# A change to a kernel

A Trainium2 kernel in Tile for eight cores. Each change is traced through the code before it is run; then its result is given, and at the end why.

## The inputs

From the reference program:

~~~python
kernel_name = 'mk_prb_d1_jaxref_r8_add70f'
~~~

The reference program's inputs, by name, type and shape, before any split over the cores:

~~~text
L0_attn_hidden_states: bfloat16 [4, 1024, 128]
L0_attn_W_q: bfloat16 [128, 128]
L0_attn_W_k: bfloat16 [128, 128]
L0_attn_W_v: bfloat16 [128, 128]
L0_attn_W_b: bfloat16 [128, 4]
L0_attn_conv_w_q: bfloat16 [128, 4]
L0_attn_conv_w_k: bfloat16 [128, 4]
L0_attn_conv_w_v: bfloat16 [128, 4]
L0_attn_fir_short_w: bfloat16 [4, 32, 3]
L0_attn_fir_long_w: bfloat16 [4, 32, 31]
L0_attn_W_fuse1: bfloat16 [512, 256]
L0_attn_b_fuse1: bfloat16 [256]
L0_attn_W_fuse2: bfloat16 [256, 16]
L0_attn_b_fuse2: bfloat16 [16]
L0_attn_others_log_tau: bfloat16 [4]
L0_attn_norm_w: bfloat16 [32]
L0_attn_W_o: bfloat16 [128, 128]
L0_ffn_Wgate: bfloat16 [128, 8]
L0_ffn_bgate: bfloat16 [8]
L0_ffn_W1: bfloat16 [8, 128, 256]
L0_ffn_b1: bfloat16 [8, 256]
L0_ffn_W2: bfloat16 [8, 128, 256]
L0_ffn_b2: bfloat16 [8, 256]
L0_ffn_Wg: bfloat16 [8, 256, 256]
L0_ffn_bg: bfloat16 [8, 256]
L0_ffn_Wl: bfloat16 [8, 256, 256]
L0_ffn_bl: bfloat16 [8, 256]
L0_ffn_W3: bfloat16 [8, 256, 128]
L0_ffn_b3: bfloat16 [8, 128]
~~~

## The kernel

This version passes the check below.

~~~python
import numpy as np
import ml_dtypes
import concourse.bass as bass
import concourse.tile as tile
from concourse import mybir
from concourse.libnrt import PhysicalAddress
from concourse.replica_groups import get_dma_mask_from_physical, logical_to_physical_core_id
BF = mybir.dt.bfloat16
F32 = mybir.dt.float32
ALU = mybir.AluOpType
AF = mybir.ActivationFunctionType
AX = mybir.AxisListType
POOL = mybir.EngineType.Pool
X = "L0_attn_hidden_states"
LEVELS = (2, 4, 8, 16, 32)
DIAG = 4096.0
HALO = 64
N = 512
def input_shard_spec():
    return {X: (("core_a", "core_b"), "hbm", None)}
def _consts():
    i = np.arange(128)
    r, c = i[:, None], i[None, :]
    blocks = {}
    blocks["ident"] = (r == c) * 1.0
    low = (r == c + 1) & (c % 2 == 0)
    blocks["m2l"] = low * 1.0 + (r == c) / DIAG
    blocks["m2u"] = low.T * 1.0 + (r == c) / DIAG
    blocks["dneg"] = (r == c) * -DIAG
    for b in LEVELS[:4]:
        same = (r // (2 * b)) == (c // (2 * b))
        blocks["mu%d" % b] = (same & ((r // b) % 2 == 0) & ((c // b) % 2 == 1)) * 1.0
    blocks["mA"] = (c >= r) * 1.0
    hb = (r // 32) == (c // 32)
    blocks["bo"] = hb * 1.0
    blocks["bo32"] = hb / 32.0
    blocks["rep"] = (r % 32 == c % 32) * 1.0
    blocks["ones"] = np.ones((128, 128))
    blocks["zero"] = np.zeros((128, 128))
    names = list(blocks)
    arr = np.concatenate([blocks[n] for n in names], axis=1).astype(ml_dtypes.bfloat16)
    return names, np.ascontiguousarray(arr)
def _route(arm, rank):
    me = int(arm) % 128
    base = arm.logical - arm.logical % 8
    phys = logical_to_physical_core_id(base + rank, arm.node_id_4)
    pa = PhysicalAddress.from_phys(phys, node_id=arm.node_id_4)
    return dict(pid=pa.pnc, routing_id=pa.rid, dma_engine_mask=get_dma_mask_from_physical(me, phys))
def kernel(tc, ins, outs):
    nc = tc.nc
    V, S, G, PE, SP = nc.vector, nc.scalar, nc.gpsimd, nc.tensor, nc.sync
    I = {k[3:]: v for k, v in ins.items()}
    x = ins[X]
    out = outs[0]
    names, arr = _consts()
    NCONST = arr.shape[1]
    cdram = nc.inline_tensor(arr, name="kconsts")
    from contextlib import ExitStack
    es = ExitStack()
    with es:
        cp = es.enter_context(tc.tile_pool(name="cp", bufs=1))
        wp = es.enter_context(tc.tile_pool(name="wp", bufs=2))
        psA = es.enter_context(tc.tile_pool(name="psA", bufs=4, space=bass.MemoryType.PSUM))
        psF = es.enter_context(tc.tile_pool(name="psF", bufs=3, space=bass.MemoryType.PSUM))
        psO = es.enter_context(tc.tile_pool(name="psO", bufs=1, space=bass.MemoryType.PSUM))
        dp = es.enter_context(tc.tile_pool(name="dp", bufs=1, space=bass.MemoryType.DRAM))
        def ct(name, shape, dt=BF):
            return cp.tile(shape, dt, name=name)
        def pa(dt=F32):
            return psA.tile([128, 512], dt, name="pa", tag="pa")
        def py_():
            return pa()[:, 0:256]
        def pf(dt=F32):
            return psF.tile([128, 512], dt, name="pf", tag="pf")
        x_h = ct("x_h", [HALO, 128])
        x_snd = ct("x_snd", [HALO, 128])
        recvS = ct("recvS", [128, 128])
        recv = ct("recv", [128, 8, 512])
        out_sb = ct("out_sb", [128, 4, 128])
        x_tm = ct("x_tm", [128, 4, 128])
        SP.dma_start(out=x_tm[:], in_=x[0].rearrange("(p t) d -> p t d", t=4))
        S.dma_start(out=x_snd[:], in_=x[0, 512 - HALO:512, :])
        ltau = ct("ltau", [128, 4])
        S.dma_start(out=ltau[:], in_=I["attn_others_log_tau"][:].partition_broadcast(128))
        wz = ct("wz", [128, 512])
        V.memset(wz[:].bitcast(F32), 0.0)
        G.memset(x_h[:].bitcast(F32), 0.0)
        G.memset(recvS[:].bitcast(F32), 0.0)
        G.memset(recv[:, 0:3].bitcast(F32), 0.0)
        V.memset(recv[:, 3:8].bitcast(F32), 0.0)
        ccm = es.enter_context(tc.collective(replica_groups=[list(range(8))], shared_outs=[x_h[:], recvS[:], recv[:]], sems=4))
        semH, semS, semO0, semO1 = ccm.sems
        S.preload_act_table_set("natural_log_exp_and_others")
        po = psO.tile([128, 512], F32, name="po", tag="po")
        for i in range(10):
            PE.matmul(po[:], lhsT=wz[:, 0:128], rhs=wz[:], start=True, stop=True)
        epsb = ct("epsb", [128, 4], F32)
        for i, v in enumerate((1e-5, 2e-6, 1e-6, 0.0)):
            V.memset(epsb[:, i:i + 1], v)
        def rsqrt(dst, src, ei, tmp):
            n = src.shape[0]
            S.activation(tmp, src, AF.Ln, bias=epsb[0:n, ei:ei + 1])
            return S.activation(dst, tmp, AF.Exp, scale=-0.5)
        cb = ct("cb", [128, NCONST])
        idt = ct("idt", [128, 128])
        SP.dma_start(out=idt[:], in_=cdram[:, 0:128])
        C = {n: cb[:, i * 128:(i + 1) * 128] for i, n in enumerate(names)}
        ident = idt[:]
        C["ident"] = ident
        wqkv = ct("wqkv", [128, 3, 128])
        cw = ct("cw", [128, 3, 512])
        ld = ((0, "attn_W_q", "attn_conv_w_q"), (1, "attn_W_k", "attn_conv_w_k"), (2, "attn_W_v", "attn_conv_w_v"))
        for i, w, c in (ld[1], ld[0], ld[2]):
            SP.dma_start(out=wqkv[:, i, :], in_=I[w][:, :])
            SP.dma_start(out=cw[:, i, :], in_=I[c][:, :].rearrange("c j -> (c j)").partition_broadcast(128))
            if i == 1:
                SP.dma_start(out=cb[:], in_=cdram[:, :])
        wb = ct("wb", [128, 4])
        SP.dma_start(out=wb[:], in_=I["attn_W_b"][:, :])
        wgate = ct("wgate", [128, 8])
        SP.dma_start(out=wgate[:], in_=I["ffn_Wgate"][:, :])
        bgate = ct("bgate", [128, 8])
        SP.dma_start(out=bgate[:], in_=I["ffn_bgate"][:].partition_broadcast(128))
        fsw = ct("fsw", [128, 3])
        flw = ct("flw", [128, 31])
        SP.dma_start(out=fsw[:], in_=I["attn_fir_short_w"][:, :, :].rearrange("h c j -> (h c) j"))
        SP.dma_start(out=flw[:], in_=I["attn_fir_long_w"][:, :, :].rearrange("h c j -> (h c) j"))
        W1 = ct("W1", [128, 8, 256])
        W2 = ct("W2", [128, 8, 256])
        Wg = ct("Wg", [128, 8, 2, 256])
        Wl = ct("Wl", [128, 8, 2, 256])
        W3 = ct("W3", [128, 8, 2, 128])
        b3 = ct("b3", [8, 128])
        wf1 = ct("wf1", [128, 4, 256])
        wf2 = ct("wf2", [128, 2, 16])
        bf2 = ct("bf2", [128, 16])
        nw = ct("nw", [128, 1])
        wo = ct("wo", [128, 128])
        brow = ct("brow", [66, 128])
        def load_ffn(lo, hi):
            SP.dma_start(out=W1[:, lo:hi], in_=I["ffn_W1"][lo:hi].rearrange("e h f -> h e f"))
            SP.dma_start(out=W2[:, lo:hi], in_=I["ffn_W2"][lo:hi].rearrange("e h f -> h e f"))
            for Wt, n in ((Wg, "Wg"), (Wl, "Wl"), (W3, "W3")):
                SP.dma_start(out=Wt[:, lo:hi].rearrange("h e k f -> h (e k) f"), in_=I["ffn_" + n][lo:hi].rearrange("e (k h) f -> h (e k) f", h=128))
        for i, n in enumerate(("b1", "b2", "bg", "bl")):
            SP.dma_start(out=brow[16 * i:16 * i + 16, :], in_=I["ffn_" + n][:, :].rearrange("e (k f) -> (e k) f", f=128))
        SP.dma_start(out=brow[64:66, :], in_=I["attn_b_fuse1"][:].rearrange("(k f) -> k f", f=128))
        load_ffn(0, 2)
        SP.dma_start(out=wf1[:], in_=I["attn_W_fuse1"][:, :].rearrange("(k p) f -> p k f", p=128))
        SP.dma_start(out=wf2[:], in_=I["attn_W_fuse2"][:, :].rearrange("(k p) f -> p k f", p=128))
        SP.dma_start(out=bf2[:], in_=I["attn_b_fuse2"][:].partition_broadcast(128))
        load_ffn(2, 5)
        for h in range(4):
            SP.dma_start(out=nw[32 * h:32 * h + 32, :], in_=I["attn_norm_w"][:].rearrange("(c o) -> c o", o=1))
        SP.dma_start(out=wo[:], in_=I["attn_W_o"][:, :])
        SP.dma_start(out=b3[:], in_=I["ffn_b3"][:, :])
        load_ffn(5, 8)
        for arm in tc.SwitchCoreId([POOL], n=128):
            rank = arm.logical % 8
            if rank % 2 == 0:
                ccm.remote_dma(x_h[:], x_snd[:], remote_sem=semH, **_route(arm, rank + 1))
            else:
                src = logical_to_physical_core_id(arm.logical - 1, arm.node_id_4)
                ne = bin(get_dma_mask_from_physical(src, int(arm) % 128)).count("1")
                ccm.wait_inc(semH, ne, acquire=[x_h[:]])
        hp = tc.high_priority(offset=1000000)
        hp.__enter__()
        st = ct("st", [128, 5, 6], F32)
        mv = ct("mv", [128, 5, 2], F32)
        rstd = ct("rstd", [128, 5], F32)
        for t in range(4):
            V.bn_stats(st[:, t], x_tm[:, t, :])
            V.bn_aggr(mv[:, t], st[:, t])
        lnv = ct("lnv", [128, 5], F32)
        lexp = rsqrt(rstd[:, 0:4], mv[:, 0:4, 1], 0, lnv[:, 0:4])
        xn = ct("xn", [128, 5, 128])
        for t in range(4):
            V.tensor_scalar(xn[:, t], x_tm[:, t, :], mv[:, t, 0:1], rstd[:, t:t + 1], ALU.subtract, ALU.mult)
        wf = ct("wf", [128, 3, 4, 128])
        for i in (1, 0, 2):
            G.tensor_mul(wf[:, i], wqkv[:, i, :].unsqueeze(1).to_broadcast([128, 4, 128]),
                         cw[:, i, :].rearrange("p (c j) -> p j c", j=4))
        xnT = ct("xnT", [128, HALO + N])
        xT = ct("xT", [128, N])
        px = pf(BF)
        for t in range(4):
            PE.transpose(px[:, t * 128:(t + 1) * 128], x_tm[:, t], ident)
        with tc.issue_after(lexp.ins):
            S.copy(xT[:].rearrange("d (p t) -> d t p", t=4), px[:].rearrange("d (t p) -> d t p", t=4))
        pn = pa(BF)
        for t in range(4):
            PE.transpose(pn[:, t * 128:(t + 1) * 128], xn[:, t], ident)
        xd = xnT[:, HALO:].rearrange("d (p t) -> d t p", t=4)
        V.tensor_copy(xd[:, 0:2], pn[:, 0:256].rearrange("d (t p) -> d t p", t=2))
        S.copy(xd[:, 2:4], pn[:, 256:512].rearrange("d (t p) -> d t p", t=2))
        for i in range(1):
            PE.matmul(po[:], lhsT=xn[:, 3], rhs=wz[:], start=True, stop=True)
        hst = V.bn_stats(st[0:HALO, 4], x_h[:])
        V.bn_aggr(mv[0:HALO, 4], st[0:HALO, 4])
        hexp = rsqrt(rstd[0:HALO, 4:5], mv[0:HALO, 4:5, 1], 0, lnv[0:HALO, 4:5])
        itau = ct("itau", [128, 4], F32)
        with tc.issue_after(hexp.ins):
            iexp = S.activation(itau[:], ltau[:], AF.Exp, scale=-1.0)
        with tc.issue_after(iexp.ins):
            spre = S.preload_act_table_set("silu_and_others")
        V.tensor_scalar(xn[0:HALO, 4], x_h[:], mv[0:HALO, 4, 0:1], rstd[0:HALO, 4:5], ALU.subtract, ALU.mult)
        xo = xnT[:, HALO:]
        kT = ct("kT", [128, N])
        qT = ct("qT", [128, N])
        VW = 32 + N + 4
        vT = ct("vT", [128, VW])
        def proj_main(i, mk):
            p = mk()
            for j in (3, 2, 1, 0):
                PE.matmul(p[:, 3 - j:], lhsT=wf[:, i, j], rhs=xnT[:, HALO:HALO - 3 + j + N], start=(j == 3), stop=False, skip_group_check=True)
            return p
        def proj_tail(i, p, dst):
            for j in (2, 1, 0):
                PE.matmul(p[:, 0:3 - j], lhsT=wf[:, i, j], rhs=xnT[:, HALO - 3 + j:HALO], start=False, stop=(j == 0), skip_group_check=True)
            return S.activation(dst, p[:], AF.Silu)
        pk = proj_main(1, pa)
        ph = pa(BF)
        PE.transpose(ph[:, 0:HALO], xn[0:HALO, 4], ident[0:HALO, 0:HALO])
        hcp = V.tensor_copy(xnT[:, 0:HALO], ph[:, 0:HALO])
        pq = proj_main(0, pa)
        proj_tail(1, pk, kT[:])
        proj_tail(0, pq, qT[:])
        PE.matmul(po[:], lhsT=C["zero"], rhs=xo, start=True, stop=False, skip_group_check=True)
        def tok(ap, t):
            return ap.rearrange("c (p t) -> c t p", t=4)[:, t, :]
        with tc.issue_after(hcp.ins):
            ftap = ct("ftap", [128, 34])
            V.tensor_copy(ftap[:, 0:31], flw[:])
            V.tensor_copy(ftap[:, 31:34], fsw[:])
            wcol = ct("wcol", [128, 4, 9])
            V.memset(wcol[:], 0.0)
            p = pa()
            ftm = ct("ftm", [128, 4, 34])
            V.tensor_mul(ftm[:], ftap[:].unsqueeze(1).to_broadcast([128, 4, 34]),
                         C["bo"].rearrange("p (h c) -> p h c", c=32)[:, :, 0:1].to_broadcast([128, 4, 34]))
            PE.matmul(p[:, 0:136], lhsT=C["rep"], rhs=ftm[:].rearrange("p h j -> p (h j)"), start=True, stop=True)
            pw = p[:, 0:136].rearrange("p (h j) -> p h j", h=4)
            for k in range(4):
                ks = slice(32 * k, 32 * k + 32)
                n = 8 if k < 3 else 7
                V.tensor_copy(wcol[ks, :, 0:n], pw[ks, :, k:k + 4 * n - 3:4])
                if k < 3:
                    V.tensor_copy(wcol[ks, :, 8:9], pw[ks, :, 31 + k:32 + k])
            wfir = ct("wfir", [128, 36, 32])
            G.tensor_mul(wfir[:], C["rep"][:, 0:32].unsqueeze(1).to_broadcast([128, 36, 32]),
                         wcol[:].rearrange("p h g -> p (h g)").unsqueeze(2).to_broadcast([128, 36, 32]))
        with tc.issue_after(hcp.ins):
            p = pf()
            for t in range(4):
                PE.matmul(p[:, t * 8:(t + 1) * 8], lhsT=tok(xT[:], t), rhs=wgate[:], start=True, stop=True)
            p2 = pf()
            PE.matmul(p2[:, 0:8], lhsT=C["ones"], rhs=wgate[:], start=True, stop=True)
            csg = ct("csg", [128, 8], F32)
            V.tensor_copy(csg[:], p2[:, 0:8])
            bgf = ct("bgf", [128, 8], F32)
            V.tensor_copy(bgf[:], bgate[:])
            gt = ct("gt", [128, 4, 8], F32)
            V.tensor_mul(gt[:], csg[:].unsqueeze(1).to_broadcast([128, 4, 8]), mv[:, 0:4, 0:1].to_broadcast([128, 4, 8]))
            V.tensor_tensor(gt[:], p[:, 0:32].rearrange("p (t e) -> p t e", t=4), gt[:], ALU.subtract)
        def halves(ap, b, which):
            return ap.rearrange("p t (n two b) -> p t n two b", two=2, b=b)[:, :, :, which, :]
        Uo = ct("Uo", [128, 4, 4, 4, 128])
        Yb = ct("Yb", [128, 5, 4, 4, 128])
        def zero_half(ap, b, which):
            f = ap.rearrange("p h t j -> p (h t) j").bitcast(F32)
            return G.memset(halves(f, b // 2, which), 0.0)
        zer = []
        for li, b in enumerate(LEVELS):
            if li < 4:
                zer.append(zero_half(Uo[:, li], b, 0))
                zer.append(zero_half(Yb[:, li], b, 1))
            else:
                zer.append(G.memset(Yb[:, li].bitcast(F32), 0.0))
        for z in zer:
            tc.add_manual_dep(z.ins, hst.ins.name, mybir.DependencyInfo(mybir.DependencyClass.Sync, mybir.DependencyReason.DATA))
        sqk = ct("sqk", [128, N])
        sqq = ct("sqq", [128, N])
        kp = ct("kp", [128, N])
        qn = ct("qn", [128, N])
        I32 = mybir.dt.int32
        def newton(dst, ms, w, nm):
            ni = ct(nm + "i", [128, w], I32)
            ny = ct(nm + "y", [128, w], I32)
            na = ct(nm + "a", [128, w], F32)
            nb = ct(nm + "b", [128, w], F32)
            V.tensor_single_scalar(ni[:], ms.bitcast(I32), 1, ALU.logical_shift_right)
            V.tensor_scalar(ny[:], ni[:], -1.0, 1597463007.0, ALU.mult, ALU.add)
            yc = ny[:].bitcast(F32)
            for k in range(2):
                V.tensor_mul(na[:], yc, yc)
                V.scalar_tensor_tensor(nb[:], na[:], -0.5, ms, ALU.mult, ALU.mult)
                V.scalar_tensor_tensor(dst if k == 1 else yc, nb[:], 1.5, yc, ALU.add, ALU.mult)
        boc = C["bo"].rearrange("p (h c) -> p h c", c=32)[:, :, 0]
        ms = ct("ms", [128, 48], F32)
        th = ct("thb", [128, 16], F32)
        ib = ct("ib", [128, 16], F32)
        pb = pa()
        for t in range(4):
            PE.matmul(pb[:, 4 * t:4 * t + 4], lhsT=xo[:, 128 * t:128 * t + 128], rhs=wb[:], start=True, stop=True)
        with tc.issue_after(spre.ins):
            S.activation(th[:], pb[:, 0:16], AF.Tanh, scale=0.5)
        V.tensor_scalar(th[:], th[:], 0.5, 0.5, ALU.mult, ALU.add)
        V.tensor_scalar(ms[:, 32:48], th[:], 1e-18, None, ALU.max)
        V.reciprocal(ib[:], ms[:, 32:48])
        V.tensor_mul(sqk[:], kT[:], kT[:])
        V.tensor_mul(sqq[:], qT[:], qT[:])
        V.memset(vT[:, 32 + N:], 0.0)
        pv0 = proj_main(2, pf)
        vsilu = proj_tail(2, pv0, vT[:, 32:32 + N])
        p = pf()
        for j in range(4):
            PE.matmul(p[:, 0:32], lhsT=wf[:, 2, j], rhs=xnT[:, HALO - 35 + j:HALO - 3 + j], start=(j == 0), stop=(j == 3))
        with tc.issue_after(vsilu.ins):
            vsilu = S.activation(vT[:, 0:32], p[:, 0:32], AF.Silu)
        ptk = pa(BF)
        for t in range(4):
            PE.transpose(ptk[:, t * 128:(t + 1) * 128], kT[:, t * 128:(t + 1) * 128], ident)
        pss = pa()
        for t in range(4):
            PE.matmul(pss[:, 4 * t:4 * t + 4], lhsT=sqk[:, 128 * t:128 * t + 128], rhs=boc, start=True, stop=True)
        for t in range(4):
            PE.matmul(pss[:, 16 + 4 * t:16 + 4 * t + 4], lhsT=sqq[:, 128 * t:128 * t + 128], rhs=boc, start=True, stop=True)
        bT = ct("bT", [128, 66], F32)
        p = pf(BF)
        PE.transpose(p[:, 0:66], brow[:], ident[0:66, 0:66])
        V.tensor_copy(bT[:], p[:, 0:66])
        hp.__exit__(None, None, None)
        V4 = ct("V4", [128, 4, VW - 4])
        pe4 = pf()
        for h in range(4):
            hs = slice(32 * h, 32 * h + 32)
            p = pf()
            for k in range(4):
                ks = slice(32 * k, 32 * k + 32)
                PE.matmul(p[ks, :], lhsT=ident[hs, hs], rhs=vT[hs, k:k + 512], start=True, stop=True, tile_position=(32 * h, 32 * k))
            S.copy(V4[:, h, 0:512], p[:])
        for h in range(4):
            for k in range(4):
                ks = slice(32 * k, 32 * k + 32)
                PE.matmul(pe4[ks, 32 * h:32 * h + 32], lhsT=ident[:, 32 * h:32 * h + 32], rhs=vT[:, 512 + k:544 + k], start=True, stop=True, tile_position=(0, 32 * k))
        S.copy(V4[:, :, 512:544], pe4[:, 0:128].rearrange("p (h u) -> p h u", h=4))
        fl = ct("fl", [128, N])
        fs = ct("fs", [128, N])
        for dst, gs in ((fs, (8,)), (fl, tuple(range(8)))):
            p = pf()
            for g in gs:
                u = 30 if g == 8 else 2 + 4 * g
                for h in range(4):
                    PE.matmul(p[32 * h:32 * h + 32, :], lhsT=wfir[:, 9 * h + g], rhs=V4[:, h, u:u + N], start=(g == gs[0]), stop=(g == gs[-1]), tile_position=(0, 32 * h), skip_group_check=True)
            S.copy(dst[:], p[:])
        hp = tc.high_priority(offset=1000000)
        hp.__enter__()
        i2 = names.index("m2l")
        pm = {}
        def dneg(h):
            pm[h] = pa()
            PE.matmul(pm[h][:], lhsT=C["dneg"], rhs=ident.unsqueeze(1).to_broadcast([128, 4, 128]), start=True, stop=False, skip_group_check=True)
        V.scalar_tensor_tensor(ms[:, 0:16], pss[:, 0:16], 1e-6, ib[:], ALU.add, ALU.mult)
        V.tensor_scalar(ms[:, 16:32], pss[:, 16:32], 1e-6, None, ALU.add)
        rr = ct("rr", [128, 48])
        newton(rr[:], ms[:], 48, "n1")
        dneg(0)
        dneg(1)
        Kt = ct("Kt", [128, 4, 128])
        B = ct("B", [128, 4, 4, 64])
        V.tensor_mul(Kt[:].rearrange("p t (h d) -> p t h d", h=4), ptk[:].rearrange("p (t h d) -> p t h d", t=4, h=4)[:, 0:4],
                     rr[:, 0:16].rearrange("p (t h) -> p t h", h=4).unsqueeze(3).to_broadcast([128, 4, 4, 32]))
        p = pa(BF)
        for t in range(4):
            PE.transpose(p[:, t * 128:(t + 1) * 128], Kt[:, t], ident)
        kcp = V.tensor_copy(kp[:, 0:256], p[:, 0:256])
        S.copy(kp[:, 256:512], p[:, 256:512])
        rqx = ct("rqx", [128, 16, 32])
        G.tensor_copy(rqx[:], rr[:, 16:32].unsqueeze(2).to_broadcast([128, 16, 32]))
        G.tensor_copy(B[:, :, :, 32:64], Kt[:].rearrange("p t (h d) -> p t h d", h=4))
        sbt = ct("sbt", [128, 16])
        V.tensor_mul(sbt[:], th[:], rr[:, 32:48])
        with tc.issue_after(kcp.ins):
            V.tensor_mul(gt[:], gt[:], rstd[:, 0:4].unsqueeze(2).to_broadcast([128, 4, 8]))
            V.tensor_add(gt[:], gt[:], bgf[:].unsqueeze(1).to_broadcast([128, 4, 8]))
            m8 = ct("m8", [128, 4, 8], F32)
            for t in range(4):
                V.max(m8[:, t], gt[:, t])
            dd = ct("dd", [128, 4], F32)
            V.tensor_tensor(dd[:], m8[:, :, 0], m8[:, :, 1], ALU.subtract)
            with tc.issue_after(spre.ins):
                S.activation(dd[:], dd[:], AF.Tanh, scale=0.5)
            w2 = ct("w2", [128, 4], F32)
            V.tensor_scalar(w2[:], dd[:], -0.5, 0.5, ALU.mult, ALU.add)
            g1 = ct("g1", [128, 4, 8], F32)
            g2 = ct("g2", [128, 4, 8], F32)
            V.tensor_tensor(g1[:], gt[:], m8[:, :, 0:1].to_broadcast([128, 4, 8]), ALU.is_ge)
            V.tensor_tensor(g2[:], gt[:], m8[:, :, 1:2].to_broadcast([128, 4, 8]), ALU.is_ge)
            V.tensor_mul(g1[:], g1[:], dd[:].unsqueeze(2).to_broadcast([128, 4, 8]))
            V.tensor_mul(g2[:], g2[:], w2[:].unsqueeze(2).to_broadcast([128, 4, 8]))
            comb = ct("comb", [128, 4, 8])
            V.tensor_add(comb[:], g1[:], g2[:])
        TTT = ct("TTT", [128, 4, 1024])
        def Tv(h, w):
            return TTT[:, h, 512 * w:512 * w + 512].rearrange("p (t j) -> p t j", t=4)
        nM = ct("nM", [128, 4, 4, 128])
        AT = ct("AT", [128, 4, 4, 128])
        def bct(ap):
            return ap.unsqueeze(1).to_broadcast([128, 4, ap.shape[-1]])
        def mask_half(ap, b, which):
            m = ap.rearrange("p (n two b) -> p n two b", two=2, b=b)[:, :, which, :]
            return m.unsqueeze(1).to_broadcast([128, 4, 128 // (2 * b), b])
        m2lu = cb[:, i2 * 128:(i2 + 2) * 128]
        for g in range(2):
            for h in (2 * g, 2 * g + 1):
                if h not in pm:
                    dneg(h)
            for t in range(4):
                ts = slice(128 * t, 128 * t + 128)
                for h in (2 * g, 2 * g + 1):
                    hs = slice(32 * h, 32 * h + 32)
                    PE.matmul(pm[h][:, ts], lhsT=kp[hs, ts], rhs=kp[hs, ts], start=False, stop=True, skip_group_check=True)
            for h in (2 * g, 2 * g + 1):
                S.activation(nM[:, h].rearrange("p t j -> p (t j)"), pm[h][:], AF.Copy, scale=-1.0)
                V.tensor_mul(TTT[:, h, 0:1024].rearrange("p (w t j) -> p w t j", w=2, t=4),
                             nM[:, h].unsqueeze(1).to_broadcast([128, 2, 4, 128]),
                             m2lu.rearrange("p (w j) -> p w j", w=2).unsqueeze(2).to_broadcast([128, 2, 4, 128]))
                V.tensor_mul(halves(Uo[:, 0, h], 2, 1), halves(nM[:, h], 2, 1), mask_half(C["mu2"], 2, 1))
        for li, b in enumerate(LEVELS[:4]):
            if li >= 1:
                for h in range(4):
                    G.tensor_mul(halves(Uo[:, li, h], b, 1), halves(nM[:, h], b, 1), mask_half(C["mu%d" % b], b, 1))
        p = pf(BF)
        for t in range(4):
            PE.transpose(p[:, t * 128:(t + 1) * 128], vT[:, 32 + t * 128:32 + (t + 1) * 128], ident)
        with tc.issue_after(kcp.ins):
            V.tensor_mul(B[:, :, :, 0:32], p[:].rearrange("p (t h d) -> p t h d", t=4, h=4)[:, 0:4],
                         sbt[:].rearrange("p (t h) -> p t h", h=4).unsqueeze(3).to_broadcast([128, 4, 4, 32]))
        p = pf()
        for t in range(4):
            PE.matmul(p[:, t * 128:(t + 1) * 128], lhsT=rqx[:, 4 * t:4 * t + 4].rearrange("p h c -> p (h c)"), rhs=ident, start=True, stop=True)
        with tc.issue_after(kcp.ins):
            V.tensor_mul(qn[:], qT[:], p[:])
        combT = ct("combT", [8, N])
        p = pf(BF)
        for t in range(4):
            PE.transpose(p[0:8, t * 128:(t + 1) * 128], comb[:, t], ident)
        S.copy(combT[:].rearrange("e (p t) -> e t p", t=4), p[0:8, :].rearrange("e (t p) -> e t p", t=4))
        cdr = dp.tile([8, N], BF, name="cdr")
        SP.dma_start(out=cdr[:, :], in_=combT[:])
        cbc = ct("cbc", [128, 8, N])
        SP.dma_start(out=cbc[:], in_=cdr[:, :].partition_broadcast(128))
        hp.__exit__(None, None, None)
        def bias(i, e, f):
            c = 16 * i + 2 * e + f
            return bT[:, c:c + 1]
        zz = {}
        ss = {}
        def pick(late):
            return pa() if late else pf()
        def ffn_x(e, late=False):
            z = wp.tile([128, 2, N], BF, name="z", bufs=3)
            zz[e] = z
            for f in range(2):
                fsl = slice(f * 128, (f + 1) * 128)
                p1 = pick(late)
                PE.matmul(p1[:], lhsT=W1[:, e, fsl], rhs=xo, start=True, stop=True)
                x1 = wp.tile([128, N], BF, name="x1", bufs=3)
                S.activation(x1[:], p1[:], AF.Identity, bias=bias(0, e, f))
                p2 = pick(late)
                PE.matmul(p2[:], lhsT=W2[:, e, fsl], rhs=xo, start=True, stop=True)
                if e >= EZ or f == 1:
                    x2 = wp.tile([128, N], BF, name="x2", bufs=3)
                    S.activation(x2[:], p2[:], AF.Identity, bias=bias(1, e, f))
                    (V if e >= EZ else G).tensor_mul(z[:, f], x1[:], x2[:])
                else:
                    V.scalar_tensor_tensor(z[:, f], p2[:], bias(1, e, f), x1[:], ALU.add, ALU.mult)
        def ffn_g(e, after, late=False):
            z = zz[e]
            for f in range(2):
                fsl = slice(f * 128, (f + 1) * 128)
                p1 = pf()
                for k in range(2):
                    PE.matmul(p1[:], lhsT=Wg[:, e, k, fsl], rhs=z[:, k], start=(k == 0), stop=(k == 1))
                sg = wp.tile([128, N], BF, name="sg")
                with tc.issue_after(after.ins):
                    act = S.activation(sg[:], p1[:], AF.Silu, bias=bias(2, e, f))
                sc = wp.tile([128, N], BF, name="sc", bufs=4)
                (V if e == 7 else G).tensor_mul(sc[:], sg[:], cbc[:, e])
                ss[e, f] = sc
            return act
        def ffn_l(e, late=False):
            z = zz[e]
            oo = wp.tile([128, 2, N], BF, name="oo")
            for f in range(2):
                fsl = slice(f * 128, (f + 1) * 128)
                p2 = pick(late)
                for k in range(2):
                    PE.matmul(p2[:], lhsT=Wl[:, e, k, fsl], rhs=z[:, k], start=(k == 0), stop=(k == 1))
                if 2 <= e < 7 or (e == 7 and f == 0):
                    lb = wp.tile([128, N], BF, name="lb")
                    S.activation(lb[:], p2[:], AF.Identity, bias=bias(3, e, f))
                    V.tensor_mul(oo[:, f], lb[:], ss[e, f][:])
                else:
                    V.scalar_tensor_tensor(oo[:, f], p2[:], bias(3, e, f), ss[e, f][:], ALU.add, ALU.mult)
            if e == 7:
                zz["oo"] = oo
                return
            for t in range(4):
                for f in range(2):
                    PE.matmul(po[:, t * 128:(t + 1) * 128], lhsT=tok(oo[:, f], t), rhs=W3[:, e, f], start=False, stop=False, skip_group_check=True)
        EA, EB, EZ = 3, 5, 3
        ffn_x(0)
        for t in range(4):
            PE.matmul(po[:, t * 128:(t + 1) * 128], lhsT=tok(combT[:], t), rhs=b3[:], start=False, stop=False, skip_group_check=True)
        for h in range(4):
            hs = slice(32 * h, 32 * h + 32)
            p = pf()
            for t in range(4):
                ts = slice(128 * t, 128 * t + 128)
                PE.matmul(p[:, ts], lhsT=kp[hs, ts], rhs=qn[hs, ts], start=True, stop=True)
            ATr = wp.tile([128, N], BF, name="ATr", bufs=4)
            S.copy(ATr[:], p[:])
            G.tensor_mul(AT[:, h], ATr[:].rearrange("p (t j) -> p t j", t=4), bct(C["mA"]))
        ffn_x(1)
        for e in range(EA):
            last_silu = ffn_g(e, spre)
            ffn_x(e + 2)
            ffn_l(e)
        hp = tc.high_priority(offset=1000000)
        hp.__enter__()
        def two(ap, b, which):
            return ap.rearrange("p (n two b) -> p n two b", two=2, b=b)[:, :, which, :]
        def mg_y(li, h):
            b = LEVELS[li]
            py = py_()
            yv = py.rearrange("p (t n b) -> p t n b", t=4, b=b)
            for t in range(4):
                PE.matmul(yv[:, t], lhsT=Uo[:, li, h, t] if b < 32 else nM[:, h, t], rhs=two(Tv(h, 0)[:, t], b, 0), start=True, stop=True)
            if b < 32:
                S.copy(halves(Yb[:, li, h], b, 0), yv)
            else:
                S.copy(Yb[32:64, li, h, :, 0:32], yv[32:64, :, 0])
                S.copy(Yb[96:128, li, h, :, 64:96], yv[96:128, :, 1])
        def mg_z(li, h):
            b = LEVELS[li]
            last = b == 32
            Y = Yb[:, li, h]
            pz = pa()
            pv = pz[:].rearrange("p (w t n b) -> p w t n b", w=2, t=4, b=b)
            for t in range(4):
                if not last:
                    if h % 2 == 0:
                        PE.matmul(pv[:, 0, t], lhsT=ident, rhs=two(Tv(h, 0)[:, t], b, 0), start=True, stop=False)
                    PE.matmul(pv[:, 0, t], lhsT=Tv(h, 1)[:, t], rhs=two(Y[:, t], b, 0), start=(h % 2 == 1), stop=True)
                PE.matmul(pv[:, 1, t], lhsT=Y[:, t], rhs=two(Tv(h, 1)[:, t], b, 1), start=True, stop=True)
            V.tensor_add(halves(Tv(h, 1), b, 1), halves(Tv(h, 1), b, 1), pv[:, 1])
            if not last:
                if h % 2 == 0:
                    S.copy(halves(Tv(h, 0), b, 0), pv[:, 0])
                else:
                    V.tensor_add(halves(Tv(h, 0), b, 0), halves(Tv(h, 0), b, 0), pv[:, 0])
        units = [(li, h) for li in range(5) for h in range(4)]
        mg_y(*units[0])
        for i in range(len(units)):
            if i + 1 < len(units):
                mg_y(*units[i + 1])
            mg_z(*units[i])
        Ysb = ct("Ysb", [64, 4, 4, 64])
        Ud = ct("Ud", [128, 4, 128])
        Wn = ct("Wn", [128, 4, 128])
        def uw_y(h):
            py = py_()
            pv = py.rearrange("p (t d) -> p t d", t=4)
            for t in range(4):
                PE.matmul(pv[0:64, t], lhsT=Tv(h, 1)[0:64, t, 0:64], rhs=B[0:64, t, h], start=True, stop=True)
            S.copy(Ysb[:, h], pv[0:64])
        def uw_z(h):
            pz = pa()
            zv = pz[:, 0:256].rearrange("p (t d) -> p t d", t=4)
            for t in range(4):
                PE.matmul(zv[64:128, t], lhsT=nM[0:64, h, t, 64:128], rhs=Ysb[:, h, t], start=True, stop=True, tile_position=(0, 64))
            V.tensor_add(B[64:128, :, h], B[64:128, :, h], zv[64:128])
        def uw_u(h):
            hs = slice(32 * h, 32 * h + 32)
            pu = pa()
            uv = pu[:, 0:256].rearrange("p (t d) -> p t d", t=4)
            for t in range(4):
                PE.matmul(uv[:, t], lhsT=Tv(h, 1)[:, t], rhs=B[:, t, h], start=True, stop=True)
            V.tensor_copy(Ud[:, :, hs], uv[:, :, 0:32])
            S.activation(Wn[:, :, hs], uv[:, :, 32:64], AF.Copy, scale=-1.0)
        uw_y(0)
        for h in range(4):
            if h + 1 < 4:
                uw_y(h + 1)
            uw_z(h)
            if h:
                uw_u(h - 1)
        uw_u(3)
        Gt = ct("Gt", [128, 4, 128])
        Nt = ct("Nt", [128, 4, 128])
        p = pa()
        for t in range(4):
            PE.matmul(p[:, t * 128:(t + 1) * 128], lhsT=Wn[:, t], rhs=Kt[:, t], start=True, stop=False)
            PE.matmul(p[:, t * 128:(t + 1) * 128], lhsT=ident, rhs=ident, start=False, stop=True)
        V.tensor_mul(Gt[:], p[:].rearrange("p (t j) -> p t j", t=4), bct(C["bo"]))
        p = pa()
        for t in range(4):
            PE.matmul(p[:, t * 128:(t + 1) * 128], lhsT=Kt[:, t], rhs=Ud[:, t], start=True, stop=True)
        V.tensor_mul(Nt[:], p[:].rearrange("p (t j) -> p t j", t=4), bct(C["bo"]))
        qt = ct("qt", [128, N])
        p = pa()
        for t in range(4):
            for h in range(4):
                PE.matmul(p[32 * h:32 * h + 32, t * 128:(t + 1) * 128], lhsT=Wn[:, t, 32 * h:32 * h + 32], rhs=AT[:, h, t], start=True, stop=True, tile_position=(0, 32 * h))
        V.tensor_add(qt[:], qn[:], p[:])
        pd = pa()
        PE.matmul(pd[:], lhsT=C["zero"], rhs=qn[:], start=True, stop=False, skip_group_check=True)
        for t in range(4):
            ts = slice(128 * t, 128 * t + 128)
            for h in range(4):
                PE.matmul(pd[32 * h:32 * h + 32, ts], lhsT=Ud[:, t, 32 * h:32 * h + 32], rhs=AT[:, h, t], start=False, stop=False, tile_position=(0, 32 * h), skip_group_check=True)
        SPt = [None]
        xs = ct("SP1", [128, 256])
        p = pa()
        PE.matmul(p[:, 0:128], lhsT=Gt[:, 0], rhs=ident, start=True, stop=True)
        S.copy(xs[:, 128:256], p[:, 0:128])
        V.tensor_copy(xs[:, 0:128], Nt[:, 0])
        SPt.append(xs)
        for t in range(1, 4):
            w = 256 if t < 3 else 128
            xs2 = ct("SP%d" % (t + 1), [128, 256])
            p = pa()
            PE.matmul(p[:, 0:w], lhsT=Gt[:, t], rhs=SPt[t][:, 0:w], start=True, stop=True)
            V.tensor_add(xs2[:, 0:128], p[:, 0:128], Nt[:, t])
            if t < 3:
                S.copy(xs2[:, 128:256], p[:, 128:256])
            SPt.append(xs2)
        Send = SPt[4][:, 0:128]
        for arm in tc.SwitchCoreId([POOL], n=128):
            rank = arm.logical % 8
            if rank % 2 == 0:
                r = _route(arm, rank + 1)
                ccm.remote_dma(recvS[:], Send, remote_sem=semS, **r)
            else:
                src = logical_to_physical_core_id(arm.logical - 1, arm.node_id_4)
                ne = bin(get_dma_mask_from_physical(src, int(arm) % 128)).count("1")
                ccm.wait_inc(semS, ne, acquire=[recvS[:]])
        qp = ct("qp", [128, N])
        V.tensor_copy(qp[:, 0:128], qt[:, 0:128])
        p = pa()
        for t in range(1, 4):
            PE.matmul(p[:, t * 128:(t + 1) * 128], lhsT=SPt[t][:, 128:256], rhs=qt[:, t * 128:(t + 1) * 128], start=True, stop=True)
        S.copy(qp[:, 128:512], p[:, 128:512])
        for t in range(1, 4):
            ts = slice(128 * t, 128 * t + 128)
            PE.matmul(pd[:, ts], lhsT=SPt[t][:, 0:128], rhs=qt[:, ts], start=False, stop=False, skip_group_check=True)
        PE.matmul(pd[:], lhsT=recvS[:], rhs=qp[:], start=False, stop=True, skip_group_check=True)
        dT = ct("dT", [128, N])
        S.activation(dT[:], pd[:], AF.Copy)
        hid = B[:].rearrange("p (f t) h d -> p f (t h d)", f=2)
        for f in range(2):
            p = pa()
            for k, r in enumerate((xo, fs[:], fl[:], dT[:])):
                PE.matmul(p[:], lhsT=wf1[:, k, f * 128:(f + 1) * 128], rhs=r, start=(k == 0), stop=(k == 3))
            with tc.issue_after(last_silu.ins):
                gel = S.activation(hid[:, f], p[:], AF.Gelu, bias=bT[:, 64 + f:65 + f])
        p = pa()
        for t in range(4):
            for f in range(2):
                PE.matmul(p[:, t * 16:(t + 1) * 16], lhsT=hid[:, f, t * 128:(t + 1) * 128], rhs=wf2[:, f], start=(f == 0), stop=(f == 1))
        lg = ct("lg", [128, 4, 4, 4], F32)
        V.tensor_add(lg[:].rearrange("p t h j -> p t (h j)"), p[:, 0:64].rearrange("p (t c) -> p t c", t=4), bct(bf2[:]))
        zt = ct("zt", [128, 16, 4], F32)
        lgv = lg[:].rearrange("p t h j -> p (t h) j")
        V.tensor_mul(zt[:, :, 0:3].rearrange("p (t h) j -> p t h j", t=4), lg[:, :, :, 0:3],
                     itau[:].unsqueeze(1).unsqueeze(3).to_broadcast([128, 4, 4, 3]))
        mx = ct("mx", [128, 16], F32)
        V.tensor_reduce(mx[:], zt[:, :, 0:3], axis=AX.X, op=ALU.max)
        V.tensor_tensor(zt[:, :, 0:3], zt[:, :, 0:3], mx[:].unsqueeze(2).to_broadcast([128, 16, 3]), ALU.subtract)
        V.tensor_copy(zt[:, :, 3:4], lgv[:, :, 3:4])
        th = ct("tg", [128, 16, 4], F32)
        S.activation(th[:], zt[:], AF.Tanh, scale=0.5)
        den = ct("den", [128, 16, 3], F32)
        ex = ct("ex", [128, 16, 3], F32)
        V.tensor_scalar(den[:], th[:, :, 0:3], -1.0, 1.0, ALU.mult, ALU.add)
        V.reciprocal(den[:], den[:])
        V.scalar_tensor_tensor(ex[:], th[:, :, 0:3], 1.0, den[:], ALU.add, ALU.mult)
        sm = ct("sm", [128, 16], F32)
        V.tensor_reduce(sm[:], ex[:], axis=AX.X, op=ALU.add)
        pr = ct("pr", [128, 16], F32)
        V.tensor_scalar(pr[:], th[:, :, 3], 0.5, 0.5, ALU.mult, ALU.add)
        pv_ = ct("pv_", [128, 16], F32)
        V.tensor_scalar(pv_[:], pr[:], 0.09, 0.9, ALU.mult, ALU.add)
        V.tensor_mul(pv_[:], pv_[:], pr[:])
        wgt = ct("wgt", [128, 16], F32)
        V.tensor_scalar(wgt[:], pv_[:], -1.0, 1.0, ALU.mult, ALU.add)
        V.reciprocal(sm[:], sm[:])
        V.tensor_mul(wgt[:], wgt[:], sm[:])
        pp = ct("pp", [128, 16, 4])
        V.tensor_mul(pp[:, :, 0:3], ex[:], wgt[:].unsqueeze(2).to_broadcast([128, 16, 3]))
        V.tensor_copy(pp[:, :, 3], pv_[:])
        ppr = TTT[:, 0:2].rearrange("p a (j t h c) -> p (a j) t h c", j=2, t=4, h=4)
        for j in range(4):
            (V if j % 2 else G).tensor_copy(ppr[:, j].rearrange("p t h c -> p (t h) c"), pp[:, :, j].unsqueeze(2).to_broadcast([128, 16, 32]))
        acc = nM[:].rearrange("p h t j -> p h (t j)")
        for j, src in enumerate((fs[:], fl[:], dT[:], vT[:, 32:32 + N])):
            p = pa()
            for t in range(4):
                PE.matmul(p[:, t * 128:(t + 1) * 128], lhsT=ppr[:, j, t].rearrange("p h c -> p (h c)"), rhs=ident, start=True, stop=True)
            V.tensor_mul(acc[:, j], src, p[:])
        o = ct("o", [128, N])
        osum = pa()
        for j in range(4):
            PE.matmul(osum[:], lhsT=ident, rhs=acc[:, j], start=(j == 0), stop=(j == 3))
        osq = ct("osq", [128, N])
        S.activation(osq[:], osum[:], AF.Square)
        S.copy(o[:], osum[:])
        p = pa()
        for t in range(4):
            PE.matmul(p[:, 4 * t:4 * t + 4], lhsT=osq[:, t * 128:(t + 1) * 128], rhs=C["bo32"].rearrange("p (h c) -> p h c", c=32)[:, :, 0], start=True, stop=True)
        ms = ct("ms2", [128, 16], F32)
        V.tensor_scalar(ms[:], p[:, 0:16], 1e-5, None, ALU.add)
        rms = ct("rms", [128, 16])
        newton(rms[:], ms[:], 16, "n2")
        rmsr = ct("rmsr", [128, 16, 32])
        V.tensor_copy(rmsr[:], rms[:].unsqueeze(2).to_broadcast([128, 16, 32]))
        orn = pa()
        for t in range(4):
            PE.matmul(orn[:, t * 128:(t + 1) * 128], lhsT=rmsr[:, 4 * t:4 * t + 4].rearrange("p h c -> p (h c)"), rhs=ident, start=True, stop=True)
        on = ct("on", [128, N])
        V.tensor_mul(on[:], o[:], orn[:])
        hp.__exit__(None, None, None)
        nwf = ct("nwf", [128, 1], F32)
        V.tensor_copy(nwf[:], nw[:])
        won = ct("won", [128, 128])
        V.tensor_scalar(won[:], wo[:], nwf[:], None, ALU.mult)
        for e in range(EA, 8):
            ffn_g(e, gel)
            if e + 2 < 8:
                ffn_x(e + 2, e >= EB)
            ffn_l(e, e >= EB)
        outv = out_sb[:].rearrange("p t d -> p (t d)")
        xv = x_tm[:].rearrange("p t d -> p (t d)")
        for t in range(4):
            PE.matmul(po[:, t * 128:(t + 1) * 128], lhsT=tok(on[:], t), rhs=won[:], start=False, stop=False, skip_group_check=True)
        last = zz["oo"]
        for t in range(4):
            for f in range(2):
                PE.matmul(po[:, t * 128:(t + 1) * 128], lhsT=tok(last[:, f], t), rhs=W3[:, 7, f], start=False, stop=(t == 3 and f == 1), skip_group_check=True)
        for hf in range(2):
            cs = slice(256 * hf, 256 * hf + 256)
            V.tensor_add(outv[:, cs], xv[:, cs], po[:, cs])
        of = out[:, :, :].rearrange("b s d -> (b s) d").rearrange("(r p t) d -> p r (t d)", r=8, t=4)
        for hf, sem in ((0, semO0), (1, semO1)):
            cs = slice(256 * hf, 256 * hf + 256)
            for arm in tc.SwitchCoreId([POOL], n=128):
                rank = arm.logical % 8
                if rank:
                    ccm.remote_dma(recv[:, rank, cs], outv[:, cs], remote_sem=sem, **_route(arm, 0))
                else:
                    tot = 0
                    for r in range(1, 8):
                        src = logical_to_physical_core_id(arm.logical + r, arm.node_id_4)
                        tot += bin(get_dma_mask_from_physical(src, int(arm) % 128)).count("1")
                    ccm.wait_inc(sem, tot, acquire=[recv[:, :, cs]])
        for hf in range(2):
            cs = slice(256 * hf, 256 * hf + 256)
            SP.dma_start(out=of[:, 0, cs], in_=outv[:, cs])
        for hf in range(2):
            cs = slice(256 * hf, 256 * hf + 256)
            SP.dma_start(out=of[:, 1:8, cs], in_=recv[:, 1:8, cs])
~~~

## The check

Each version is built for the chip and then run in the instruction-level simulator with its race detector on. The run must end, and the outputs must be finite and agree with the reference within bounds. A version can fail by a data race, a semaphore race, a deadlock, NaN or inf, wrong values, a read of memory that it has not written, or a refusal by the build. The simulator fills memory that was never written with NaN and refuses most reads of bytes that still belong to an earlier tile. Tile gives a tile its slot at its first write; tiles of one tag take their slots in the order in which the code first writes them, while other ready work may be reordered; a deadlock over slots is found when the kernel is built.

## Change 1, to the kernel above

~~~diff
--- before.py
+++ after.py
@@ -60,18 +60,24 @@
     with es:
         cp = es.enter_context(tc.tile_pool(name="cp", bufs=1))
         wp = es.enter_context(tc.tile_pool(name="wp", bufs=2))
-        psA = es.enter_context(tc.tile_pool(name="psA", bufs=4, space=bass.MemoryType.PSUM))
-        psF = es.enter_context(tc.tile_pool(name="psF", bufs=3, space=bass.MemoryType.PSUM))
+        psA = es.enter_context(tc.tile_pool(name="psA", bufs=1, space=bass.MemoryType.PSUM))
+        psF = es.enter_context(tc.tile_pool(name="psF", bufs=1, space=bass.MemoryType.PSUM))
         psO = es.enter_context(tc.tile_pool(name="psO", bufs=1, space=bass.MemoryType.PSUM))
         dp = es.enter_context(tc.tile_pool(name="dp", bufs=1, space=bass.MemoryType.DRAM))
         def ct(name, shape, dt=BF):
             return cp.tile(shape, dt, name=name)
+        rot = {"pa": 0, "pf": 0}
+        def bank(pool, nm, n, dt):
+            i = rot[nm]
+            rot[nm] = i + 1
+            w = 512
+            return pool.tile([128, w], dt, name="%s%d" % (nm, i), offset=2048 * (i % n))
         def pa(dt=F32):
-            return psA.tile([128, 512], dt, name="pa", tag="pa")
+            return bank(psA, "pa", 4, dt)
         def py_():
             return pa()[:, 0:256]
         def pf(dt=F32):
-            return psF.tile([128, 512], dt, name="pf", tag="pf")
+            return bank(psF, "pf", 3, dt)
         x_h = ct("x_h", [HALO, 128])
         x_snd = ct("x_snd", [HALO, 128])
         recvS = ct("recvS", [128, 128])
~~~

### Trace

1. The diff, hunk by hunk.
   - `psA` goes from `bufs=4` to `bufs=1`, and `psF` from `bufs=3` to `bufs=1`. `psO` stays at one bank.
   - `rot` and `bank(...)` are new. Tile number i of a family gets its own name (`pa0`, `pa1`, ...) and the fixed byte offset `2048 * (i % n)`.
   - `pa()` calls `bank` with n=4 and `pf()` with n=3. The shared tags "pa" and "pf" are gone. `py_()` still goes through `pa()`.

2. Space. The `pa` offsets are 0, 2048, 4096 and 6144, and the `pf` offsets are 0, 2048 and 4096. An F32 tile is 512*4 = 2048 bytes, one bank. A BF tile is 512*2 = 1024 bytes at a bank start. The highest ends are 8192 and 6144 bytes, and `po` adds 2048, for 16384 bytes in all. That is the 16 KiB per partition that the Trainium skill's PSUM page gives. No tile crosses a bank and no two offsets meet inside one bank. How the pool adds up its size for offset tiles is not printed; a maximum over the ends fits exactly.

3. What changes in slot choice. Before, a new "pa" tile could take whichever of four slots was free. Now tile i must take the bank of tile i-4, so it needs that tile finished even when other banks are idle. The question for each call is whether tile i-n has had its last access in code before the first write of tile i.

4. The `pf` calls from the start: `px`=0, the gate `p`=1, `p2`=2, `pv0`=3, the halo `p`=4, the `brow` `p`=5, `pe4`=6, the four `p` of the head loop 7 to 10, `fs` 11, `fl` 12. Does `pe4` (bank 0) clash with number 9 (also bank 0)? `pe4` is created first, but its first write is `PE.matmul(pe4[ks, 32 * h:32 * h + 32], ...)`, after the loop. Number 9 is read by `S.copy(V4[:, h, 0:512], p[:])` before that. Number 12 comes after the `S.copy` that reads `pe4`. A slot is taken at first write, so this order can be met.

5. Early `pa` calls: `pn`=0, `pk`=1, `ph`=2, `pq`=3, the tap `p`=4, `pb`=5, `ptk`=6, `pss`=7, `pm[0]`=8, `pm[1]`=9, the `Kt` transpose `p`=10, `pm[2]`=11, `pm[3]`=12.
   - Number 10 wants bank 2 from `ptk`, whose reader `V.tensor_mul(Kt[:]...)` stands before it.
   - Number 11 wants bank 3 from `pss`, read by the two `ms` instructions earlier.
   - Number 12 wants bank 0 from `pm[0]`, read by `S.activation(nM[:, h]...)` in the g=0 trip; `dneg(3)` runs in the g=1 trip. These close.

6. The merge loop. The first `mg_y` is 13. In trip i, `mg_y(i+1)` is 14+2i and `mg_z(i)` is 15+2i. Trip 0 gives 14 and 15, trip 9 gives 32 and 33, trip 18 gives 50 and 51, and trip 19 has only z, at 52. Each tile is read inside its own function, so four calls later it is finished in code.

7. The `uw` part. `uw_y(0)`=53. h=0 gives 54, 55; h=1 gives 56, 57, 58; h=2 gives 59, 60, 61; h=3 gives 62, 63; `uw_u(3)`=64. All are read within their own function. The products for `Gt`, `Nt` and `qt` are 65, 66 and 67, each read by the following vector instruction.

8. `pd = pa()` is number 68, so bank 68 % 4 = 0. It is opened by `PE.matmul(pd[:], lhsT=C["zero"], rhs=qn[:], start=True, stop=False, ...)`, and its last access is `S.activation(dT[:], pd[:], AF.Copy)`. The calls between, up to number 72, are: `SP1` p=69 (bank 1), t=1 p=70 (bank 2), t=2 p=71 (bank 3), and t=3 p=72, 72 % 4 = 0. Number 72 is placed on the bank of the open `pd`. This does not rest on the absolute count: it is the fourth `pa()` after `pd`.

9. Can `pd` finish before number 72 is written? Its last matmul is `PE.matmul(pd[:], lhsT=recvS[:], rhs=qp[:], start=False, stop=True, ...)`. It reads `recvS`, which the second `SwitchCoreId` block acquires with `ccm.wait_inc(semS, ne, acquire=[recvS[:]])`. The same block reads `Send = SPt[4][:, 0:128]` in `ccm.remote_dma(recvS[:], Send, ...)`. `SPt[4]` is written by `V.tensor_add(xs2[:, 0:128], p[:, 0:128], Nt[:, t])` at t=3, and that `p` is number 72.

10. The cycle, then: number 72 waits for the release of `pd`; `pd` waits for the matmul on `recvS`; that waits for the switch block; the block waits for `SPt[4]`; `SPt[4]` waits for number 72. All arms are built in one program, and a conditional block is scheduled as one unit, so the arm without the send does not free it. Even taken at run time, an odd core's `recvS` needs the even core's `SPt[4]`, which is stuck behind that core's own `pd`.

11. Does another order avoid it? Number 72 cannot go before `pd`'s first write without holding the code order back; `pd` needs only `qn` and `C["zero"]`, while number 72 needs `SPt[3]`, and `pd` comes first in the code. If overlap of two offset tiles were not tracked at all, number 72's `start=True` would overwrite columns 0 to 127 of `pd`, clear the `has_written` bits of the whole bank and so spoil the open sums of `pd`. The printed text does not settle that, but a tile taking a slot waits for its release, which points to the cycle.

12. Remaining places. The `qp` tile is 73 (bank 1) and its predecessor 69 is read by then. The two fuse tiles are 74 and 75. The following `osum` and `orn` are each read within four calls. In `ffn_x` and `ffn_l`, each tile is consumed within two further calls of its family: `p1` is read before `p2` is written. No second cycle is found there.

13. Weighing. Sizes and bank bounds fit, and every rotation closes except `pd` against the t=3 state tile. That clash holds on any schedule that writes `pd` first. The forecast is a slot deadlock found at build, with wrong values or a race as the lesser alternative if offset overlap goes untracked.

Verdict before the run: it deadlocks (chance of passing: 5 in 100).

### Result

The version deadlocked.

~~~text
concourse.bass_interp.DeadlockException: Deadlock detected!
Tile pa72_1443 (needed by I-1444, InstMatmult from kernel.py::640) is waiting for a slot of tag 'offset=0 bytes=2048 bufs=1 align_bytes=32' of pool 'psA' (bufs=1); all of that tag's slots are held by pa68_1409.
Tile pf55_1727 (needed by I-1728, InstMatmult from kernel.py::477) is waiting for a slot of tag 'offset=2048 bytes=2048 bufs=1 align_bytes=32' of pool 'psF' (bufs=1); all of that tag's slots are held by pf52_1708.
Tile pf56_1732 (needed by I-1733, InstMatmult from kernel.py::473) is waiting for a slot of tag 'offset=4096 bytes=2048 bufs=1 align_bytes=32' of pool 'psF' (bufs=1); all of that tag's slots are held by pf53_1715.
Tile pf60_1762 (needed by I-1763, InstMatmult from kernel.py::490) is waiting for a slot of tag 'offset=0 bytes=2048 bufs=1 align_bytes=32' of pool 'psF' (bufs=1); all of that tag's slots are held by pf57_1736.
If the tiles on a line above must be live at the same time, raise bufs= for their tag or give some of them another tag.
If tiles on the same bytes must be live at the same time, give one of them other bytes, for example with offset= or a larger ring window.
Core 0, ins I-1445, InstTensorTensor from kernel.py::641 deadlocked waiting for instruction I-1444, InstMatmult from kernel.py::640 to complete in instruction I-1445
Core 0, ins I-1446, BassTileSwitchBlock from kernel.py::646 deadlocked waiting for instruction I-1445, InstTensorTensor from kernel.py::641 to complete in instruction I-1446
Core 0, ins I-1585, InstMatmult from kernel.py::664 deadlocked waiting for instruction I-1564, InstRemoteWaitInc from kernel.py::654 to complete in instruction I-1585
Core 0, ins I-1585, InstMatmult from kernel.py::664 deadlocked waiting for instruction I-1520, InstRemoteWaitInc from kernel.py::654 to complete in instruction I-1585
Core 0, ins I-1585, InstMatmult from kernels/tile_own_68040277ad
~~~

## Trying a fix

Steps 8 to 10 found this: `pa72`, the t=3 state tile, waits at offset 0 for `pa68`, which is `pd`. The three `pf` lines follow, through `gel` waiting on `dT`. The repair here moves that tile off the bank of `pd`; one skipped number keeps the fixed offsets.

~~~diff
--- before.py
+++ after.py
@@ -636,4 +636,6 @@
         for t in range(1, 4):
             w = 256 if t < 3 else 128
+            if t == 3:
+                rot["pa"] += 1
             xs2 = ct("SP%d" % (t + 1), [128, 256])
             p = pa()
~~~

The t=3 tile becomes 73 on bank 1, where 69 is already read. The `qp` tile is 74 on bank 2, and the fuse tiles are 75 on bank 3 and 76 on bank 0, after `dT` has read `pd`. Later tiles are all consumed within four calls, and `pf` waits then point only backwards in code. PSUM space is unchanged. The remaining risk is a fault that the build's deadlock hid; it weighs little. Chance of passing: 91 in 100.

The patched version passed the check.

The pass confirms that moving the t=3 tile off the bank of `pd` ends the deadlock, and that the three `pf` waits needed no mend of their own. It shows nothing of a chip, where the patched version was not run. The patch cures the fault for the check and keeps the fixed offsets. It gives up one step of the even rotation: `t == 3` must be recounted if a `pa()` call is added or removed while `pd` is open. The printed code shows no other tile that needs this.

## Why change 1 failed

The rule is that a tile placed by offset waits for the last use of the earlier tile on its bytes, even when other banks are idle. It comes from the tool's source, and the message shows it as a tag with `bufs=1` for each offset.

Before the change, one tag with `bufs=4` protected these lines: `pd` kept one slot, and the state tiles took whichever of the other three was free.

On a chip. The build stops while the instructions are being ordered, so no program exists and nothing reaches a chip.

The trace in hindsight. The forecast was right, by the true cause: steps 8 and 9 and the cycle of step 10 hold, and so do the counts in steps 4 to 8. An even core's arm announces no count on `recvS`, so its own `pd` needs nothing from a peer. In the build the cycle rests on the switch block being ordered as one unit.

Step 12 says that "`p1` is read before `p2` is written". That is the order of the code, and the schedule need not keep it across banks. In `ffn_x(5)`, f=1 takes pf56 for `p1` and pf57 for `p2`, and the message shows pf57 holding its slot while pf56 still waits for one.

Step 12 also left out `ffn_g`. Its tiles pf52 and pf53 are held because their Silu is queued behind `gel`. These stalls follow from the first one, since the patched version keeps the `pf` offsets and passes.

The result settles step 11's doubt: overlap of offset tiles is tracked. It settles step 2's too, since the patched version keeps the same offsets and no refusal for space came.

To carry over. When a shared PSUM tag with several buffers is replaced by fixed offsets taken in rotation, find each tile that stays open across later calls. Check whether any later call that lands on its bank must finish before it can be released.
